# A change to a kernel

A Trainium2 kernel in raw Bass. Each change is traced through the code before it is run; then its result is given, and at the end why.

## The inputs

From the reference program:

~~~python
kernel_name = 'mk_gnn_resnorm_d4_gnn_r32_fb7b30'
~~~

The reference program's inputs, by name, type and shape:

~~~text
x: float32 [3125, 128]
src: int32 [103125]
dst: int32 [103125]
edge_attr_6: float32 [103125, 6]
edge_weight: float32 [103125]
L0_gnn_W1: float32 [128, 128]
L0_gnn_b1: float32 [128]
L0_gnn_W2: float32 [128, 128]
L0_gnn_b2: float32 [128]
L0_gnn_Wres: float32 [128, 128]
L0_gnn_bres: float32 [128]
L1_gnn_W1a: float32 [128, 128]
L1_gnn_b1a: float32 [128]
L1_gnn_W1b: float32 [128, 128]
L1_gnn_b1b: float32 [128]
L1_gnn_W2a: float32 [128, 128]
L1_gnn_b2a: float32 [128]
L1_gnn_W2b: float32 [128, 128]
L1_gnn_b2b: float32 [128]
L2_gnn_W: float32 [128, 128]
L2_gnn_bias: float32 [128]
L2_gnn_W_phi: float32 [128, 128]
L3_gnn_W: float32 [128, 128]
L3_gnn_b: float32 [128]
L3_gnn_We: float32 [6, 128]
L3_gnn_be: float32 [128]
~~~

## The kernel

This version passes the check below. Parts that the changes do not touch are left out, as marked.

~~~python
from contextlib import ExitStack
import concourse.bass as bass
from concourse import mybir
F32 = mybir.dt.float32
F16 = mybir.dt.float16
BF16 = mybir.dt.bfloat16
I32 = mybir.dt.int32
ALU = mybir.AluOpType
ACT = mybir.ActivationFunctionType
AX = mybir.AxisListType.X
NODES = 3125
EDGES = 103125
D = 128
NP = 125
NC = NODES // NP
SLOTS = 64
PAIRS = (NC + 1) // 2
BT4 = 4
BLOCK = 256
NBLK = -(-(EDGES + SLOTS) // BLOCK)
EP = NBLK * BLOCK
FE = 8
BATCH = 128 // FE
LO = 2 * NC
STEP_AT = (0, 32, 64, 96, NP)
STEPS = len(STEP_AT) - 1
BT = 4
UT = 2 * BT
UNITS = -(-NP // UT)
LAST_T = NP - UT * (UNITS - 1)
UNITS_TO = (4, 8, 12, UNITS)
PAIR_COLS = 128
SLOTS3 = 3
LAST_BANK = 6
SUM_BANK = 7
GRP = 4
GROUPS = -(-NC // GRP)
GCOL = GRP * NP
CG = 5
KCH = 5
W_KS = ((0, 12), (12, NC))
ROUNDS = 8
S8_REST = FE * (NC - BATCH)
EPS_LN = 1e-5
GAMMA = 0.1
EPS_STEP = 0.1
WEIGHT_MAX = 1000.0
X_MAX = 60.0
X_SCALE = 1024.0
L1_MAX = 1.0
TILES = EP // 128
ORDERED = -(-EDGES // 128)
ROUND_MAGIC = 1.5 * 2 ** 23
def chunks_of(g):
    return min(GRP, NC - GRP * g)
def layer_of(r):
    return [0, 1, 1, 2, 2, 2, 2, 3][r]
def build_program(nc, x, edge_pairs, edge_w, dst_blocks, edge_feats, w, out):
    ctx = ExitStack()
    with ctx:
        def sb(name, shape, dt=F32):
            return ctx.enter_context(nc.sbuf_tensor(name, shape, dt))
        def sem(name):
            return ctx.enter_context(nc.semaphore(name))
        count_mats = nc.dram_tensor("count_mats", (PAIRS, 128, NC * 2 * NP), F16).ap()
        weight_mats = nc.dram_tensor("weight_mats", (PAIRS, 128, NC * 2 * NP), F32).ap()
        table = nc.dram_tensor("edge_table", (EP, 3), F32).ap()
        ps = ctx.enter_context(nc.psum_tensor("ps", [128, 8, 512], F32))
# ... lines 69 to 71 left out
        sum0 = x_buf[:, 84:84 + PAIRS * 2 * NP]
        XT = sb("XT", [D, NODES])
        parts_even = sb("parts_even", [NP, 2, NC, D], F16)
        S8 = sb("S8", [NP, NC, FE])
        dinv = sb("dinv", [NP, NC])
        degr = sb("degr", [NP, NC])
        dval = sb("dval", [NP, NC + 1])
        eps_col = sb("eps_col", [128, 1])
        one_col = sb("one_col", [128, 1])
        inv_n = sb("inv_n", [NP, NC])
        self_hi = sb("self_hi", [NP, NC])
        self_lo = sb("self_lo", [NP, NC])
        Wn = {k: sb("sb_" + k, [D, D]) for k in ("L0_W1", "L0_W2", "L0_Wres", "L3_W")}
        WT = {k: sb("sbT_" + k, [D, D]) for k in ("L1_W1a", "L1_W1b", "L1_W2a", "L1_W2b", "L2_W", "L2_Wphi")}
# ... lines 86 to 90 left out
        bcol = sb("bcol", [D, 3])
        brow = sb("brow", [NP, 5, D])
        stats = sb("stats", [NP, 2, GRP, 6])
        mv = sb("mv", [NP, 2, GRP, 2])
        std = sb("std", [NP, 2, GRP])
        rstd = sb("rstd", [NP, 2, GRP])
        ptrf = sb("ptrf", [NP, NC])
        blkf = sb("blkf", [NP, NC])
        blki = sb("blki", [NP, NC], I32)
        ptr3 = sb("ptr3", [NP, NC], I32)
        ptr8 = sb("ptr8", [NP, NC], I32)
        flags = sb("flags", [128, 5])
        mode = sb("mode", [1, 1], I32)
        ARENA = 155520
        arena = sb("arena", [128, ARENA // 4])
        def at(off, parts, shape, dt=F32):
            size = 4 if dt in (F32, I32) else 2
            n = 1
            for s in shape:
                n *= s
            assert off % 4 == 0 and off + n * size <= ARENA, (off, shape)
            v = arena[0:parts, off // 4:off // 4 + -(-n * size // 4)]
            if dt != F32:
                v = v.bitcast(dt)[:, 0:n]
            names = "abcde"[:len(shape)]
            if len(shape) > 1:
                v = v.rearrange(f"p ({' '.join(names)}) -> p {' '.join(names)}",
                                **{names[i]: shape[i] for i in range(1, len(shape))})
            return v
        blk_first = at(82000, NBLK // BT4, [BT4], I32)
        blk_firstf = at(82016, NBLK // BT4, [BT4])
        blk_ones = at(82032, NBLK // BT4, [1], F16)
        node_no = at(75000, NBLK // BT4, [NC, NP], F16)
        before = at(0, NBLK // BT4, [BT4, NC, NP], F16)
        dblk = at(0, NP, [NC, BLOCK], I32)
        cmp2 = at(25600, NP, [NC, BLOCK])
        t_rows = at(51200, 128, [TILES, 3])
        t_pairs = at(60896, 128, [TILES, 2], I32)
        t_w = at(67360, 128, [TILES])
        sdw = at(51200, NP, [NC, SLOTS, 3])
        w_slots = at(0, NP, [NC, SLOTS])
        rec = [at(75000 + 6656 * i, NP, [NC + 1, SLOTS]) for i in range(5)]
        hiR, loR, w1R, w2R, cntR = rec
        w1h = at(70656, NP, [NC + 1, SLOTS], F16)
        raw_w = at(108280, D, [6, D])
        here = at(88000, 128, [ORDERED], I32)
        after = at(91232, 128, [ORDERED], I32)
        STG_C = NC * 2 * NP
# ... lines 139 to 141 left out
        STEP_MAX = max(z - a for a, z in zip(STEP_AT, STEP_AT[1:]))
# ... lines 143 to 155 left out
        RING = 4
# ... lines 157 to 161 left out
        Y = [at(108000 + 2048 * i, NP, [GRP, D]) for i in range(2)]
        Z = [at(112096 + 2048 * i, NP, [GRP, D]) for i in range(2)]
# ... lines 164 to 166 left out
        S8T = at(143328, 128, [2, NP])
        W8_by_chunk = at(144328, 128, [BATCH, D])
        g_hot = [at(12500 * i, 128, [NODES]) for i in range(2)]
        g_sum = at(25000, 128, [NODES])
        g_node = at(37500, 128, [NODES])
        g_pairs = at(50000, 128, [TILES, 2], I32)
        g_dst = at(56464, 128, [TILES])
        g_feats = at(59696, 128, [TILES, FE])
        g_rows = at(116192, NP, [NC, D])
        g_x = [at(85552 + 512 * i, 128, [D]) for i in range(2)]
        g_f8 = [at(86576 + 32 * i, 128, [FE]) for i in range(2)]
        g_idx = [at(86640 + 4 * i, 128, [1], I32) for i in range(2)]
        g_zero = at(86656, 128, [128])
        h_dram = nc.dram_tensor("h_rows", (NODES, D), F32).ap()
        def parts(r):
            return parts_odd if r % 2 else parts_even
        def rows32(r):
            if r % 2:
                return at(116192, NP, [NC, D])
            return parts_even[:, :, :, :].rearrange("p a c f -> p (a c f)").bitcast(F32).rearrange("p (c f) -> p c f", f=D)
        consts = sem("consts")
        x_in = sem("x_in")
        first_in = sem("first_in")
        w_in = sem("w_in")
        first_ps = sem("first_ps")
        blk_ok = sem("blk_ok")
        dblk_in = [sem(f"dblk_in{i}") for i in range(NC // CG)]
        ptr_ok = sem("ptr_ok")
        sd_in = [sem(f"sd_in{i}") for i in range(NC // CG)]
        attrs_in = [sem(f"attrs_in{i}") for i in range(3)]
        attrs_ok = sem("attrs_ok")
        w8_ps = sem("w8_ps")
        w8_ok = sem("w8_ok")
# ... lines 200 to 203 left out
        table_in = sem("table_in")
        table_ok = sem("table_ok")
        table_out = sem("table_out")
# ... lines 207 to 230 left out
        order_in = sem("order_in")
# ... lines 232 to 261 left out
        items = [(r, g, m) for r in range(1, ROUNDS) for g in range(GROUPS)
                 for m in ((0, 1) if layer_of(r) == 2 else (0,))]
        item_no = {it: i for i, it in enumerate(items)}
        SUMS_PAD = 5
        OUT_PAD = 4
        def by_mode(eng, fast, general):
            eng.wait_ge(mode_ok, 1)
            m = eng.value_load(mode[0:1, 0:1], min_val=0, max_val=384)
            with eng.If(m == 0):
                fast()
            with eng.Else():
                general()
        block = ctx.enter_context(nc.Block())
        @block.sync
        def _(sp):
            sp.dma_start(blk_first, dst_blocks[:, 0:1].rearrange("(p a) o -> p (a o)", a=BT4),
                         allow_slow_non_contiguous=True).then_inc(first_in, 16)
            sp.dma_start(t_pairs, edge_pairs.rearrange("(p t) c -> p t c", t=TILES)).then_inc(table_in, 16)
            sp.dma_start(t_w, edge_w.rearrange("(p t) -> p t", t=TILES)).then_inc(table_in, 16)
            sp.dma_start(Xn[:, :, :], x.rearrange("(p c) f -> p c f", c=NC)).then_inc(x_in, 16)
            for k, t in Wn.items():
                sp.dma_start(t[:, :], w[k]).then_inc(w_in, 16)
            for i, k in enumerate(WT):
                sp.dma_start(raw_w[:, i, :], w[k]).then_inc(w_in, 16)
            for i, k in enumerate(("L0_b1", "L1_b1a", "L1_b2a")):
                sp.dma_start(bcol[:, i:i + 1], w[k].rearrange("(d o) -> d o", o=1),
                             allow_slow_non_contiguous=True).then_inc(w_in, 16)
            for i, k in enumerate(("L0_b2", "L0_bres", "L1_b1b", "L1_b2b", "L2_bias")):
                sp.dma_start(brow[:, i, :], w[k].rearrange("(o d) -> o d", o=1).to_broadcast([NP, D])).then_inc(w_in, 16)
            sp.wait_ge(consts, 2)
            sp.dma_start(W8[0:1, :], w["L3_b"].rearrange("(o d) -> o d", o=1)).then_inc(w_in, 16)
            sp.dma_start(W8[2:FE, :], w["L3_We"]).then_inc(w_in, 16)
            sp.dma_start(be_row[:, :], w["L3_be"].rearrange("(o d) -> o d", o=1)).then_inc(w_in, 16)
            flat = dst_blocks.rearrange("a b -> (a b)")
            for i, t in enumerate((here, after)):
                sp.dma_start(t, flat[i:i + 128 * ORDERED].rearrange("(p t) -> p t", p=128)).then_inc(order_in, 16)
            sp.wait_ge(table_ok, 1)
            sp.dma_start(table.rearrange("(p t) c -> p t c", t=TILES), t_rows).then_inc(table_out, 16)
            def store_out(g):
                q = GROUPS * (ROUNDS - 1) + g
                sp.wait_ge(y_ready, g + 1)
                n = chunks_of(g)
                sp.dma_start(out.rearrange("(p c) f -> p c f", c=NC)[:, GRP * g:GRP * g + n, :],
                             Z[q % 2][:, 0:n, :]).then_inc(y_out[g % 2], 16)
            def stores():
                for g in range(GROUPS):
                    store_out(g)
                sp.wait_ge(y_out[0], 16 * ((GROUPS + 1) // 2))
                sp.wait_ge(y_out[1], 16 * (GROUPS // 2))
            def general():
                sp.dma_start(g_pairs, edge_pairs.rearrange("(p t) c -> p t c", t=TILES)).then_inc(g_in, 16)
                sp.dma_start(g_feats, edge_feats.rearrange("(p t) c -> p t c", t=TILES)).then_inc(g_in, 16)
                stores()
            def fast_loads():
                sp.sem_inc(stg_free, 2)
                with sp.Fori(0, PAIRS) as q:
                    sp.wait_ge(counts_out, UNITS * q + UNITS)
                    sp.dma_start(count_mats[bass.ds(q, 1)].rearrange("a p n -> (a p) n"),
                                 stg_all[:, bass.ds(q % 2, 1), 0:STG_C // 2].bitcast(F16).rearrange("p a n -> p (a n)")).then_inc(mats_out, 16)
                    sp.wait_ge(weights_out, UNITS * q + UNITS + OUT_PAD)
                    sp.dma_start(weight_mats[bass.ds(q, 1)].rearrange("a p n -> (a p) n"),
                                 stg_all[:, bass.ds(q % 2, 1), STG_C // 2:].rearrange("p a n -> p (a n)")).then_inc(mats_out, 16)
                    sp.wait_ge(mats_out, 32 * q + 32)
                    sp.sem_inc(stg_free, 1)
# ... lines 326 to 336 left out
                        sp.dma_start(ring_c[i % RING][:, 0:n, :, :].rearrange("p q k n -> p q (k n)"),
                                     count_mats[2 * g:2 * g + n].rearrange("q p n -> p q n")).then_inc(slot_in[i % RING], 16)
                stores()
            by_mode(sp, fast_loads, general)
        @block.gpsimd
        def _(pool):
            nc.gpsimd.iota(node_no, [[1, NC], [NC, NP]], base=-(NODES // 2), channel_multiplier=0,
                           allow_small_or_imprecise_dtypes=True)
            nc.gpsimd.memset(blk_ones, 1.0).then_inc(node_no_ok, 1)
            nc.gpsimd.memset(ident[:, :], 0.0)
            nc.gpsimd.memset(eps_col[:, :], EPS_LN)
            nc.gpsimd.memset(one_col[:, :], 1.0)
            nc.gpsimd.iota(dval[:, :], [[1, NC + 1]], base=0, channel_multiplier=NC,
                           allow_small_or_imprecise_dtypes=True)
            nc.gpsimd.iota(self_hi[:, :], [[0, NC]], base=0, channel_multiplier=1,
                           allow_small_or_imprecise_dtypes=True)
            nc.gpsimd.iota(self_lo[:, :], [[1, NC]], base=1, channel_multiplier=0,
                           allow_small_or_imprecise_dtypes=True)
            nc.gpsimd.memset(W8[:, :], 0.0).then_inc(consts, 1)
            pool.wait_ge(consts, 1)
            nc.gpsimd.affine_select(out=ident[:, :], in_=ident[:, :], compare_op=ALU.not_equal, fill=1.0,
                                    base=0, pattern=[[-1, 128]], channel_multiplier=1).then_inc(consts, 1)
            pool.wait_ge(blk_ok, 1)
            for c in range(NC):
                nc.gpsimd.indirect_dma_start(dblk[:, c, :], None, dst_blocks,
                                             bass.IndirectOffsetOnAxis(blki[:, c:c + 1], 0)).then_inc(dblk_in[c // CG], 16)
            table_v = table.rearrange("(a b) t -> a (b t)", b=SLOTS)
            pool.wait_ge(table_out, 16)
            for c in range(NC):
                if c % CG == 0:
                    pool.wait_ge(ptr_ok, c // CG + 1)
                nc.gpsimd.indirect_dma_start(sdw[:, c].rearrange("p s t -> p (s t)"), None, table_v,
                                             bass.IndirectOffsetOnAxis(ptr3[:, c:c + 1], 1)).then_inc(sd_in[c // CG], 16)
            nc.gpsimd.iota(slot_no, [[1, SLOTS]], base=0, channel_multiplier=0,
                           allow_small_or_imprecise_dtypes=True)
            nc.gpsimd.iota(iota_hi, [[1, 128]], base=0, channel_multiplier=0,
                           allow_small_or_imprecise_dtypes=True)
            nc.gpsimd.iota(iota_lo, [[1, LO]], base=0, channel_multiplier=0,
                           allow_small_or_imprecise_dtypes=True).then_inc(iotas, 1)
            def general():
                nc.gpsimd.iota(g_node, [[1, NC], [NC, NP]], base=0, channel_multiplier=0,
                               allow_small_or_imprecise_dtypes=True)
                nc.gpsimd.memset(g_zero, 0.0).then_inc(g_consts, 1)
                pool.wait_ge(g_in, 32)
                for r in range(ROUNDS):
                    if r:
                        pool.wait_ge(parts_ready, GROUPS * r)
                        pool.dma_start(h_dram.rearrange("(p c) f -> p c f", c=NC), g_rows).then_inc(g_stored, 16)
                        pool.wait_ge(g_stored, 16 * r)
                    with pool.Fori(0, TILES // 2) as i:
                        for j in range(2):
                            tile = TILES * r + 2 * i + j
                            pool.wait_ge(g_used, tile + TILES + 1)
                            nc.gpsimd.tensor_copy(g_idx[j], g_pairs[:, bass.ds(2 * i + j, 1), 0]).then_inc(g_idx_ok, 1)
                            pool.wait_ge(g_idx_ok, tile + 1)
                            pool.sem_inc(g_idx_seen, 1)
                            nc.gpsimd.indirect_dma_start(g_x[j], None, h_dram if r else x,
                                                         bass.IndirectOffsetOnAxis(g_idx[j], 0)).then_inc(g_x_in[j], 16)
            def fast():
                feats_v = edge_feats.rearrange("(a b) t -> a (b t)", b=SLOTS)
                for c in range(NC):
                    if c >= 3:
                        pool.wait_ge(attrs_ok, c - 2)
                    nc.gpsimd.indirect_dma_start(attrs[c % 3].rearrange("p s t -> p (s t)"), None, feats_v,
                                                 bass.IndirectOffsetOnAxis(ptr8[:, c:c + 1], 1)).then_inc(attrs_in[c % 3], 16)
            by_mode(pool, fast, general)
        @block.vector
        def _(dve):
            v = nc.vector
            chain = [0]
            def link(ins):
                ins.then_inc(dve_chain, 1)
                chain[0] += 1
                dve.wait_ge(dve_chain, chain[0])
            dve.wait_ge(first_in, 16)
            link(v.tensor_scalar(blk_firstf, blk_first, -float(NODES // 2), None, ALU.add))
            dve.wait_ge(node_no_ok, 1)
            for a in range(BT4):
                v.tensor_scalar(before[:, a], node_no, blk_firstf[:, a:a + 1], None, ALU.is_gt).then_inc(before_ok, 1)
            dve.wait_ge(table_in, 32)
            v.tensor_copy(t_rows[:, :, 0:2], t_pairs)
            v.tensor_copy(t_rows[:, :, 2], t_w).then_inc(table_ok, 1)
            d_c = dval[:, 0:NC].unsqueeze(2)
            dve.wait_ge(first_ps, 1)
            link(v.tensor_scalar(blkf[:, :], ps[0:NP, 0, 0:NC], -1.0, 0.0, ALU.add, ALU.max))
            v.tensor_copy(blki[:, :], blkf[:, :]).then_inc(blk_ok, 1)
            dve.wait_ge(consts, 2)
            dve.wait_ge(order_in, 32)
            link(v.memset(flags[:, :], 0.0))
            link(v.tensor_tensor(after, after, here, ALU.subtract))
            link(v.tensor_reduce(flags[:, 0:1], after, AX, ALU.min))
            link(v.tensor_scalar(flags[:, 0:1], flags[:, 0:1], 0.0, None, ALU.is_lt))
            dve.wait_ge(x_in, 16)
            link(v.tensor_reduce(flags[0:NP, 4:5], Xn[:, :, :].rearrange("p c f -> p (c f)"), AX, ALU.max,
                                 apply_absolute_value=True))
            link(v.tensor_scalar(flags[0:NP, 4:5], flags[0:NP, 4:5], X_MAX, None, ALU.is_gt))
            dve.wait_ge(round_ok, 1)
            v.scalar_tensor_tensor(parts_even[:, 1], Xn[:, :, :], X_SCALE, parts_even[:, 0], ALU.mult,
                                   ALU.subtract).then_inc(parts0_ok, 1)
            dve.wait_ge(wt_ps, len(WT))
            for i, k in enumerate(WT):
                src = ps[:, 4 + i // 4, (i % 4) * D:(i % 4) * D + D]
# ... lines 439 to 453 left out
            for i, k in enumerate(("L1_W1a", "L1_W1b", "L1_W2a", "L1_W2b")):
                v.tensor_reduce(l1_max[:, i:i + 1], WT[k][:, :], AX, ALU.max, apply_absolute_value=True)
            v.tensor_reduce(l1_max[:, 4:5], bcol[:, 1:3], AX, ALU.max, apply_absolute_value=True)
            link(v.tensor_reduce(l1_max[0:1, 5:6], brow[0:1, 2, :], AX, ALU.max, apply_absolute_value=True))
            link(v.tensor_reduce(flags[:, 3:4], l1_max, AX, ALU.max))
            link(v.tensor_scalar(flags[:, 3:4], flags[:, 3:4], L1_MAX, None, ALU.is_gt))
            for i in range(NC // CG):
                cs = slice(CG * i, CG * i + CG)
                dve.wait_ge(dblk_in[i], 16 * CG)
                link(v.tensor_tensor(cmp2[:, cs], dblk[:, cs], d_c[:, cs].to_broadcast([NP, CG, BLOCK]), ALU.is_lt))
                link(v.tensor_reduce(ptrf[:, cs], cmp2[:, cs], AX, ALU.add))
                link(v.scalar_tensor_tensor(ptrf[:, cs], blkf[:, cs], float(BLOCK), ptrf[:, cs], ALU.mult, ALU.add))
                link(v.tensor_scalar(ptrf[:, cs], ptrf[:, cs], float(EP - SLOTS), None, ALU.min))
                v.tensor_scalar(ptr3[:, cs], ptrf[:, cs], 3.0, None, ALU.mult)
                v.tensor_scalar(ptr8[:, cs], ptrf[:, cs], float(FE), None, ALU.mult).then_inc(ptr_ok, 1)
            last = SLOTS - 1
            v.memset(code_base[0:64], -2.0)
            v.memset(code_base[64:128], -1.0)
            for r_ in rec[:4]:
                v.memset(r_[:, NC, :], 0.0)
            v.tensor_copy(hiR[:, 0:NC, last], self_hi[:, :])
# ... lines 475 to 477 left out
            for i in range(NC // CG):
                cs = slice(CG * i, CG * i + CG)
                dve.wait_ge(sd_in[i], 16 * CG)
                source, weight = sdw[:, cs, 0:last, 0], sdw[:, cs, :, 2]
                hi, lo, w1, w2 = (r_[:, cs, 0:last] for r_ in rec[:4])
# ... lines 483 to 492 left out
                v.scalar_tensor_tensor(lo, lo, 1.0, cnt[:, :, 0:last], ALU.add, ALU.mult)
                v.tensor_copy(w1, w1h[:, cs, 0:last]).then_inc(rec_ok, 1)
            dve.wait_ge(rec_ok, NC // CG)
            v.tensor_reduce(flags[0:NP, 1:2], cntR[:, 0:NC, last], AX, ALU.max)
            link(v.tensor_reduce(flags[0:NP, 2:3], w_max, AX, ALU.max))
            link(v.tensor_scalar(flags[0:NP, 2:3], flags[0:NP, 2:3], WEIGHT_MAX, None, ALU.is_gt))
            v.tensor_reduce(flags[:, 0:1], flags[:, :], AX, ALU.max).then_inc(flag_ok, 1)
            v.tensor_reduce(S8[:, :, 0], cntR[:, 0:NC, :], AX, ALU.add)
            link(v.tensor_reduce(S8[:, :, 1], w_slots, AX, ALU.add))
            def degrees():
                link(v.tensor_scalar(inv_n[:, :], S8[:, :, 0], 1.0, None, ALU.max))
                link(v.reciprocal(inv_n[:, :], inv_n[:, :]))
                v.tensor_scalar(degr[:, :], S8[:, :, 1], 1.0, None, ALU.add).then_inc(deg_ok, 1)
            degrees()
            dve.wait_ge(flag_ps, 1)
# ... lines 508 to 511 left out
                def code(cols, wide):
                    return cols.rearrange("p q t j -> p (q t) j").unsqueeze(2).to_broadcast([128, n, wide // 2, 2])
                def numbers(row, wide):
                    return row.rearrange("p (a j) -> p a j", j=2).unsqueeze(1).to_broadcast([128, n, wide // 2, 2])
# ... lines 516 to 541 left out
            def split(r, g, n, src, general):
                if general:
                    if r and g == 0:
                        dve.wait_ge(g_stored, 16 * r)
                    v.tensor_copy(g_rows[:, GRP * g:GRP * g + n, :], src).then_inc(parts_ready, 1)
                    dve.wait_ge(parts_ready, GROUPS * r + g + 1)
                    return
                to = parts(r + 1)
                cs = slice(GRP * g, GRP * g + n)
                link(v.tensor_copy(to[:, 0, cs, :], src))
                v.tensor_tensor(to[:, 1, cs, :], src, to[:, 0, cs, :], ALU.subtract).then_inc(parts_ready, 1)
            def scaled(r, g, n, src, z, scale, general):
                if general:
                    link(v.tensor_tensor(z, src, scale, ALU.mult))
                    split(r, g, n, z, True)
                else:
                    v.tensor_tensor(rows32(r + 1)[:, GRP * g:GRP * g + n, :], src, scale, ALU.mult).then_inc(parts_ready, 1)
            def first_sum(q, general):
                r, g = divmod(q, GROUPS)
# ... lines 561 to 580 left out
                if layer_of(r) == 0:
                    v.tensor_tensor(t1, xt, pa, ALU.add).then_inc(t1_ready, 1)
                elif layer_of(r) == 1:
                    inv = inv_deg[:, g, 0:n]
# ... lines 585 to 596 left out
            def finish(q, general):
# ... lines 598 to 604 left out
                def bias(k):
                    return brow[:, k:k + 1, :].to_broadcast([NP, n, D])
# ... lines 607 to 613 left out
                elif r == 1:
                    if g >= 2:
                        dve.wait_ge(s3_done, q - 1)
                    v.tensor_tensor(y, pc, bias(2), ALU.add).then_inc(s2_read, 1)
                    dve.wait_ge(s2_read, q + 1)
                    v.tensor_scalar(y, y, 0.0, None, ALU.max).then_inc(v_ready, 1)
                    dve.wait_ge(v_ready, q + 1)
                    split(r, g, n, y, general)
                elif r == 2:
                    dve.wait_ge(s3_done, q - 1)
                    v.tensor_tensor(y, pc, bias(3), ALU.add).then_inc(s2_read, 1)
                    dve.wait_ge(s2_read, q + 1)
                    link(v.scalar_tensor_tensor(y, y, 0.0, xn, ALU.max, ALU.add))
# ... lines 627 to 630 left out
                elif layer_of(r) == 2:
                    cn = Cn[:, cs, :]
                    link(v.tensor_tensor(y, pb, scale, ALU.mult))
                    v.tensor_tensor(y, y, pc, ALU.add).then_inc(s2_read, 1)
                    dve.wait_ge(s2_read, q + 1)
                    v.tensor_tensor(y, y, bias(4), ALU.add).then_inc(pre_tanh, 1)
                    dve.wait_ge(tanh_ok, q - 3 * GROUPS + 1)
                    if r < 6:
                        v.scalar_tensor_tensor(cn, z, EPS_STEP, cn, ALU.mult, ALU.add).then_inc(v_ready, 1)
                        dve.wait_ge(v_ready, q + 1)
                        scaled(r, g, n, cn, z, scale, general)
# ... lines 642 to 647 left out
                else:
                    v.scalar_tensor_tensor(y, pc, 0.0, xn, ALU.max, ALU.add).then_inc(s2_read, 1)
                    dve.wait_ge(s2_read, q + 1)
                    if g >= 2:
                        dve.wait_ge(y_out[g % 2], 16 * (g // 2))
                    layer_norm(z, y, i, n).then_inc(y_ready, 1)
            def attributes(c):
                buf = attrs[c % 3]
                link(v.tensor_scalar(slot_used, slot_no, S8[:, c, 0:1], None, ALU.is_lt))
                dve.wait_ge(attrs_in[c % 3], 16 * (c // 3 + 1))
                link(v.tensor_tensor(buf, buf, slot_used.unsqueeze(2).to_broadcast([NP, SLOTS, FE]), ALU.mult))
                v.tensor_reduce(S8[:, c, 2:FE], buf[:, :, 2:FE].rearrange("p s f -> p f s"), AX, ALU.add).then_inc(attrs_ok, 1)
            def spread_w8():
                v.tensor_tensor(W8_by_chunk, W8_rep[:, :].unsqueeze(1).to_broadcast([128, BATCH, D]),
                                own_chunk[:, :].unsqueeze(2).to_broadcast([128, BATCH, D]), ALU.mult).then_inc(w8_ok, 1)
            def fast():
                dve.wait_ge(iotas, 1)
# ... lines 665 to 682 left out
            def general():
# ... lines 684 to 687 left out
                def one_hots(a, m):
                    with dve.Fori(0, TILES // 2) as i:
                        for j in range(2):
                            tile = bass.ds(2 * i + j, 1)
                            dve.wait_ge(g_used, TILES * a + 2 * i + j + 1)
                            if a == 0:
                                v.tensor_copy(g_f8[j], g_feats[:, tile, :].rearrange("p a f -> p (a f)"))
                            v.tensor_scalar(g_hot[j], g_node, g_dst[:, tile], g_feats[:, tile, m],
                                            ALU.is_equal, ALU.mult).then_inc(g_hot_ok, 1)
                def take(a, n_part):
                    dve.wait_ge(g_used, TILES * (a + 1) + 2)
                    for g in range(GROUPS):
                        n = chunks_of(g) * NP
                        ins = v.tensor_copy(g_sum[0:n_part, GCOL * g:GCOL * g + n], ps[0:n_part, g, 0:n])
                    ins.then_inc(g_taken, 1)
                    dve.wait_ge(g_taken, a + 1)
# ... lines 704 to 722 left out
            def count_again(path):
                def run():
                    at_branch = chain[0], lns[0]
                    path()
                    chain[0], lns[0] = at_branch
                return run
            by_mode(dve, count_again(fast), count_again(general))
        @block.scalar
        def _(act):
            s = nc.scalar
            for g in range(GROUPS):
                n = chunks_of(g) * NP
                act.wait_ge(xt_ps, g + 1)
                s.activation(XT[:, GCOL * g:GCOL * g + n], ps[:, 6 + g % 2, 0:n], ACT.Copy).then_inc(xt0_ok, 1)
            act.wait_ge(x_in, 16)
            s.activation(parts_even[:, 0], Xn[:, :, :], ACT.Copy, scale=X_SCALE).then_inc(round_ok, 1)
            for b in range(16):
                g, k = divmod(b, 4)
                n = min(4, PAIRS - 4 * g)
                act.wait_ge(col_ps, b + 1)
                src = ps[:, b % 4, 0:n * NP].rearrange("p (q t) -> p q t", t=NP).unsqueeze(3).to_broadcast([128, n, NP, 2])
                if k == 1:
# ... lines 745 to 748 left out
                ins.then_inc(col_ok, 1)
            act.wait_ge(deg_ok, 1)
            s.activation(degr[:, :], degr[:, :], ACT.Sqrt).then_inc(sq_ok, 1)
            def relu_bias(q):
                r, g = divmod(q, GROUPS)
                n = chunks_of(g) * NP
                act.wait_ge(s1_done, q + 1)
                if q >= 2:
                    act.wait_ge(s2_done, q - 1)
                s.activation(T2[q % 2][:, 0:n], ps[:, 2 + q % 2, 0:n], ACT.Relu if r == 0 else ACT.Identity,
                             bias=bcol[:, r:r + 1]).then_inc(t2_ready, 1)
            def columns(q):
                r, g = divmod(q, GROUPS)
                n = chunks_of(g) * NP
                act.wait_ge(s3_done, q + 1)
                s.activation(XT[:, GCOL * g:GCOL * g + n], ps[:, 6 + q % 2, 0:n], ACT.Copy).then_inc(xt_ready, 1)
            def fast():
                def sums_of(u, weight):
                    if u == UNITS - 1:
                        src = ps[:, LAST_BANK, 0:LAST_T * 2 * LO].rearrange("p (t m j) -> p m t j", t=LAST_T, j=2)
                    else:
                        bank = 2 * (u % SLOTS3)
                        src = ps[:, bank:bank + 2, :].rearrange("p b (t m j) -> p m (b t) j", t=BT, j=2)
                    return src[:, NC * weight:NC * weight + NC]
                def leave(q, odd, u):
                    n = 2 * (LAST_T if u == UNITS - 1 else UT)
                    cols = slice(2 * UT * u, 2 * UT * u + n)
                    act.wait_ge(sums_ok, UNITS * q + u + 1 + SUMS_PAD)
                    s.activation(stg_c[odd][:, :, cols].rearrange("p k (t j) -> p k t j", j=2), sums_of(u, 0),
                                 ACT.Copy).then_inc(counts_out, 1)
                    s.activation(stg_w[odd][:, :, cols].rearrange("p k (t j) -> p k t j", j=2), sums_of(u, 1),
                                 ACT.Copy).then_inc(weights_out, 1)
                def sum_out(q):
                    act.wait_ge(agg0_done, q + 3)
                    s.activation(sum0[:, bass.ds(q * (2 * NP), 2 * NP)].rearrange("p (j t) -> p j t", j=2),
                                 ps[:, SUM_BANK, 0:2 * NP].rearrange("p (t j) -> p j t", j=2), ACT.Copy,
                                 scale=1.0 / X_SCALE).then_inc(sum0_out, 1)
                def pair(q, odd, first=False):
                    act.wait_ge(stg_free, q + 1)
                    act.wait_ge(agg0_done, q + 1)
                    for u in range(UNITS):
                        leave(q, odd, u)
                    if not first:
                        sum_out(q - 1)
# ... lines 793 to 799 left out
            def general():
                act.wait_ge(deg_ok, 2)
                s.activation(degr[:, :], degr[:, :], ACT.Sqrt).then_inc(sq_ok, 1)
                after_build(True)
            def after_build(general):
                def take_degrees(g):
                    n = chunks_of(g) * NP
                    act.wait_ge(rep_ps, g + 1)
                    s.activation(inv_deg[:, g, 0:n], ps[:, g % 2, 0:n], ACT.Copy).then_inc(rep_ok, 1)
                if general:
# ... lines 810 to 812 left out
                for q in range(ROUNDS * GROUPS):
# ... lines 814 to 819 left out
                    if r == 7 and g == 0:
                        act.wait_ge(s8_ps, 1)
                        s.activation(S8T[:, 0, :], ps[:, 3, 0:NP], ACT.Copy)
                        s.activation(S8T[0:S8_REST, 1, :], ps[0:S8_REST, 3, NP:2 * NP], ACT.Copy).then_inc(s8_ok, 1)
                    if not general and 1 <= q and (q - 1) // GROUPS < 7:
                        columns(q - 1)
                    if layer_of(r) == 2:
                        act.wait_ge(pre_tanh, q - 3 * GROUPS + 1)
                        s.activation(Z[i][:, 0:n, :], Y[i][:, 0:n, :], ACT.Tanh).then_inc(tanh_ok, 1)
                    if r in (0, 2, 6, 7):
                        lns[0] += 1
                        act.wait_ge(var_ready, lns[0])
                        s.activation(std[:, i, 0:n], mv[:, i, 0:n, 1], ACT.Sqrt, bias=eps_col[0:NP, :]).then_inc(std_ready, 1)
                    if general and r < 6:
                        columns(q)
            by_mode(act, fast, general)
        @block.tensor
        def _(pe):
            t = nc.tensor
            for a in range(BT4):
                pe.wait_ge(before_ok, a + 1)
                for c in range(NC):
                    ins = t.matmul(ps[0:NP, 0, c:c + 1], before[:, a, c, :], blk_ones,
                                   start=(a == 0 and c == 0), stop=(a == BT4 - 1), skip_group_check=True)
            ins.then_inc(first_ps, 1)
            pe.wait_ge(consts, 2)
            pe.wait_ge(x_in, 16)
            for g in range(GROUPS):
                if g >= 2:
                    pe.wait_ge(xt0_ok, g - 1)
                for c in range(chunks_of(g)):
                    ins = t.transpose(ps[:, 6 + g % 2, c * NP:c * NP + NP], Xn[:, GRP * g + c, :], ident[0:NP, 0:NP])
                ins.then_inc(xt_ps, 1)
            pe.wait_ge(w_in, 16 * 21)
            for i, k in enumerate(WT):
                t.transpose(ps[:, 4 + i // 4, (i % 4) * D:(i % 4) * D + D], raw_w[:, i, :], ident[:, :]).then_inc(wt_ps, 1)
            for b in range(16):
                g, k = divmod(b, 4)
                if k == 0:
                    pe.wait_ge(rec_ok, -(-min(8 * g + 8, NC) // CG))
                if b >= 4:
                    pe.wait_ge(col_ok, b - 3)
                else:
                    pe.wait_ge(ptr_ok, 1)
                for j in range(min(4, PAIRS - 4 * g)):
                    q = 4 * g + j
# ... lines 866 to 931 left out
            def transposes(q):
                r, g = divmod(q, GROUPS)
                pe.wait_ge(v_ready, q + 1)
                if q >= 2:
                    pe.wait_ge(xt_ready, q - 1)
                for c in range(chunks_of(g)):
                    k = GRP * g + c
                    src = Y[q % 2][:, c, :] if r == 1 else Cn[:, k, :] if 3 <= r < 6 else Xn[:, k, :]
                    ins = t.transpose(ps[:, 6 + q % 2, c * NP:c * NP + NP], src, ident[0:NP, 0:NP])
                ins.then_inc(s3_done, 1)
            def need_parts(r, g, k_end):
                if g == 0:
                    if r == 0:
                        pe.wait_ge(parts0_ok, 1)
                    else:
                        pe.wait_ge(parts_ready, GROUPS * (r - 1) + -(-k_end // GRP))
# ... lines 948 to 968 left out
                def weight_steps(slot, m, ks):
                    for k in ks:
                        if n == GCOL:
                            rhs = slot[:, :, k - W_KS[m][0], :]
                        else:
                            rhs = slot[:, 0, k - W_KS[m][0], 0:2 * NP:2]
                        ins = t.matmul(o, xs[:, k, :], rhs, start=(k == 0), stop=(k == NC - 1))
                    return ins
                def earlier_1():
                    if q >= 1:
                        product1(q - 1)
                    if q >= 2 and (q - 2) // GROUPS < 7:
                        transposes(q - 2)
                def earlier_2():
                    if q >= 1:
                        product2(q - 1)
# ... lines 985 to 1022 left out
            def spread_degrees(g):
                if g >= 2:
                    pe.wait_ge(rep_ok, g - 1)
                for c in range(chunks_of(g)):
                    k = GRP * g + c
                    ins = t.matmul(ps[:, g % 2, c * NP:c * NP + NP], inv_n[:, k:k + 1].to_broadcast([NP, 128]),
                                   ident[0:NP, 0:NP], start=True, stop=True)
                ins.then_inc(rep_ps, 1)
            def spread_w8():
                t.matmul(ps[:, SUM_BANK, 0:D], eights[:, :], W8[:, :],
                         start=True, stop=True).then_inc(w8_ps, 1)
            def fast():
# ... lines 1035 to 1040 left out
                def sum_counts(q, odd, ks):
                    o = ps[:, SUM_BANK, 0:2 * NP]
                    for k in ks:
                        if k == 0:
                            pe.wait_ge(sum0_out, q + 1)
                        for j in range(2):
                            ins = t.matmul(o, parts_even[:, j, k, :], stg_c[odd][0:NP, k, :],
                                           start=(k == 0 and j == 0), stop=(k == NC - 1 and j == 1),
                                           skip_group_check=True)
                        if k == NC - 1:
                            ins.then_inc(agg0_done, 1)
                def places(u):
                    if u == UNITS - 1:
                        return [(LAST_BANK, 2 * LO, LAST_T)]
                    return [(2 * (u % SLOTS3) + i, PAIR_COLS, BT) for i in range(2)]
                def pair(q, odd, first=False):
                    for u in range(UNITS):
# ... lines 1058 to 1062 left out
                        for i, (bank, wide, n) in enumerate(places(u)):
                            for e in range(n):
                                o = wide * e
                                T = UT * u + BT * i + e - STEP_AT[step]
# ... lines 1067 to 1148 left out
_WEIGHTS = {
# ... lines 1150 to 1156 left out
def kernel(**inputs):
# ... lines 1158 to 1176 left out
    aps = {k: nc.dram_tensor("in_" + k, a.shape, mybir.dt.from_np(a.dtype), kind="ExternalInput").ap()
           for k, a in arrays.items()}
    out = nc.dram_tensor("out", (NODES, D), F32, kind="ExternalOutput").ap()
# ... lines 1180 to 1184 left out
~~~

## The check

Each version is built for the chip and then run in the instruction-level simulator with its race detector on. The run must end, and the outputs must be finite and agree with the reference within bounds. A version can fail by a data race, a semaphore race, a deadlock, NaN or inf, wrong values, a read of memory that it has not written, or a refusal by the build. The simulator fills memory that was never written with NaN and refuses most reads of bytes that still belong to an earlier tile.

## Change 1, to the kernel above

~~~diff
--- before.py
+++ after.py
@@ -5,6 +5,7 @@
 F16 = mybir.dt.float16
 BF16 = mybir.dt.bfloat16
 I32 = mybir.dt.int32
+U32 = mybir.dt.uint32
 ALU = mybir.AluOpType
 ACT = mybir.ActivationFunctionType
 AX = mybir.AxisListType.X
@@ -15,9 +16,12 @@
 NC = NODES // NP
 SLOTS = 64
 PAIRS = (NC + 1) // 2
-BT4 = 4
+BT4 = 5
 BLOCK = 256
-NBLK = -(-(EDGES + SLOTS) // BLOCK)
+WIN = BT4 * BLOCK
+NBLK = BT4 * -(-(EDGES + SLOTS) // WIN)
+FIND = 8
+FINDS = -(-NC // FIND)
 EP = NBLK * BLOCK
 FE = 8
 BATCH = 128 // FE
@@ -75,7 +79,7 @@
         S8 = sb("S8", [NP, NC, FE])
         dinv = sb("dinv", [NP, NC])
         degr = sb("degr", [NP, NC])
-        dval = sb("dval", [NP, NC + 1])
+        dval = sb("dval", [NP, FINDS * FIND])
         eps_col = sb("eps_col", [128, 1])
         one_col = sb("one_col", [128, 1])
         inv_n = sb("inv_n", [NP, NC])
@@ -95,16 +99,16 @@
         std = sb("std", [NP, 2, GRP])
         rstd = sb("rstd", [NP, 2, GRP])
         ptrf = sb("ptrf", [NP, NC])
-        blkf = sb("blkf", [NP, NC])
-        blki = sb("blki", [NP, NC], I32)
+        win_at = sb("win_at", [NP, 1])
+        win_ati = sb("win_ati", [NP, 1], I32)
         ptr3 = sb("ptr3", [NP, NC], I32)
         ptr8 = sb("ptr8", [NP, NC], I32)
-        flags = sb("flags", [128, 5])
+        flags = sb("flags", [128, 6])
         mode = sb("mode", [1, 1], I32)
         ARENA = 155520
         arena = sb("arena", [128, ARENA // 4])
         def at(off, parts, shape, dt=F32):
-            size = 4 if dt in (F32, I32) else 2
+            size = 4 if dt in (F32, I32, U32) else 2
             n = 1
             for s in shape:
                 n *= s
@@ -118,12 +122,13 @@
                                 **{names[i]: shape[i] for i in range(1, len(shape))})
             return v
         blk_first = at(82000, NBLK // BT4, [BT4], I32)
-        blk_firstf = at(82016, NBLK // BT4, [BT4])
-        blk_ones = at(82032, NBLK // BT4, [1], F16)
-        node_no = at(75000, NBLK // BT4, [NC, NP], F16)
-        before = at(0, NBLK // BT4, [BT4, NC, NP], F16)
-        dblk = at(0, NP, [NC, BLOCK], I32)
-        cmp2 = at(25600, NP, [NC, BLOCK])
+        blk_firstf = at(82032, NBLK // BT4, [BT4])
+        blk_ones = at(82064, NBLK // BT4, [1], F16)
+        node_no = at(75000, NBLK // BT4, [NP], F16)
+        before = at(18000, NBLK // BT4, [BT4, NP], F16)
+        win_i = at(20000, NP, [WIN], I32)
+        win = at(26000, NP, [WIN + FINDS * FIND])
+        found = at(32000, NP, [FINDS, FIND], U32)
         t_rows = at(51200, 128, [TILES, 3])
         t_pairs = at(60896, 128, [TILES, 2], I32)
         t_w = at(67360, 128, [TILES])
@@ -190,7 +195,7 @@
         w_in = sem("w_in")
         first_ps = sem("first_ps")
         blk_ok = sem("blk_ok")
-        dblk_in = [sem(f"dblk_in{i}") for i in range(NC // CG)]
+        win_in = sem("win_in")
         ptr_ok = sem("ptr_ok")
         sd_in = [sem(f"sd_in{i}") for i in range(NC // CG)]
         attrs_in = [sem(f"attrs_in{i}") for i in range(3)]
@@ -278,25 +283,16 @@
                          allow_slow_non_contiguous=True).then_inc(first_in, 16)
             sp.dma_start(t_pairs, edge_pairs.rearrange("(p t) c -> p t c", t=TILES)).then_inc(table_in, 16)
             sp.dma_start(t_w, edge_w.rearrange("(p t) -> p t", t=TILES)).then_inc(table_in, 16)
+            flat = dst_blocks.rearrange("a b -> (a b)")
+            for i, t in enumerate((here, after)):
+                sp.dma_start(t, flat[i:i + 128 * ORDERED].rearrange("(p t) -> p t", p=128)).then_inc(order_in, 16)
             sp.dma_start(Xn[:, :, :], x.rearrange("(p c) f -> p c f", c=NC)).then_inc(x_in, 16)
-            for k, t in Wn.items():
-                sp.dma_start(t[:, :], w[k]).then_inc(w_in, 16)
-            for i, k in enumerate(WT):
-                sp.dma_start(raw_w[:, i, :], w[k]).then_inc(w_in, 16)
-            for i, k in enumerate(("L0_b1", "L1_b1a", "L1_b2a")):
-                sp.dma_start(bcol[:, i:i + 1], w[k].rearrange("(d o) -> d o", o=1),
-                             allow_slow_non_contiguous=True).then_inc(w_in, 16)
-            for i, k in enumerate(("L0_b2", "L0_bres", "L1_b1b", "L1_b2b", "L2_bias")):
-                sp.dma_start(brow[:, i, :], w[k].rearrange("(o d) -> o d", o=1).to_broadcast([NP, D])).then_inc(w_in, 16)
+            sp.wait_ge(table_ok, 1)
+            sp.dma_start(table.rearrange("(p t) c -> p t c", t=TILES), t_rows).then_inc(table_out, 16)
             sp.wait_ge(consts, 2)
             sp.dma_start(W8[0:1, :], w["L3_b"].rearrange("(o d) -> o d", o=1)).then_inc(w_in, 16)
             sp.dma_start(W8[2:FE, :], w["L3_We"]).then_inc(w_in, 16)
             sp.dma_start(be_row[:, :], w["L3_be"].rearrange("(o d) -> o d", o=1)).then_inc(w_in, 16)
-            flat = dst_blocks.rearrange("a b -> (a b)")
-            for i, t in enumerate((here, after)):
-                sp.dma_start(t, flat[i:i + 128 * ORDERED].rearrange("(p t) -> p t", p=128)).then_inc(order_in, 16)
-            sp.wait_ge(table_ok, 1)
-            sp.dma_start(table.rearrange("(p t) c -> p t c", t=TILES), t_rows).then_inc(table_out, 16)
             def store_out(g):
                 q = GROUPS * (ROUNDS - 1) + g
                 sp.wait_ge(y_ready, g + 1)
@@ -340,13 +336,15 @@
             by_mode(sp, fast_loads, general)
         @block.gpsimd
         def _(pool):
-            nc.gpsimd.iota(node_no, [[1, NC], [NC, NP]], base=-(NODES // 2), channel_multiplier=0,
+            nc.gpsimd.iota(node_no, [[NC, NP]], base=-(NODES // 2), channel_multiplier=0,
                            allow_small_or_imprecise_dtypes=True)
             nc.gpsimd.memset(blk_ones, 1.0).then_inc(node_no_ok, 1)
             nc.gpsimd.memset(ident[:, :], 0.0)
             nc.gpsimd.memset(eps_col[:, :], EPS_LN)
             nc.gpsimd.memset(one_col[:, :], 1.0)
-            nc.gpsimd.iota(dval[:, :], [[1, NC + 1]], base=0, channel_multiplier=NC,
+            nc.gpsimd.iota(dval[:, :], [[1, FINDS * FIND]], base=0, channel_multiplier=NC,
+                           allow_small_or_imprecise_dtypes=True)
+            nc.gpsimd.iota(win[:, WIN:], [[1, FINDS * FIND]], base=0, channel_multiplier=NC,
                            allow_small_or_imprecise_dtypes=True)
             nc.gpsimd.iota(self_hi[:, :], [[0, NC]], base=0, channel_multiplier=1,
                            allow_small_or_imprecise_dtypes=True)
@@ -357,14 +355,13 @@
             nc.gpsimd.affine_select(out=ident[:, :], in_=ident[:, :], compare_op=ALU.not_equal, fill=1.0,
                                     base=0, pattern=[[-1, 128]], channel_multiplier=1).then_inc(consts, 1)
             pool.wait_ge(blk_ok, 1)
-            for c in range(NC):
-                nc.gpsimd.indirect_dma_start(dblk[:, c, :], None, dst_blocks,
-                                             bass.IndirectOffsetOnAxis(blki[:, c:c + 1], 0)).then_inc(dblk_in[c // CG], 16)
+            nc.gpsimd.indirect_dma_start(win_i, None, dst_blocks.rearrange("(a b) c -> a (b c)", b=BT4),
+                                         bass.IndirectOffsetOnAxis(win_ati[:, :], 1)).then_inc(win_in, 16)
             table_v = table.rearrange("(a b) t -> a (b t)", b=SLOTS)
             pool.wait_ge(table_out, 16)
             for c in range(NC):
-                if c % CG == 0:
-                    pool.wait_ge(ptr_ok, c // CG + 1)
+                if c % FIND == 0:
+                    pool.wait_ge(ptr_ok, c // FIND + 1)
                 nc.gpsimd.indirect_dma_start(sdw[:, c].rearrange("p s t -> p (s t)"), None, table_v,
                                              bass.IndirectOffsetOnAxis(ptr3[:, c:c + 1], 1)).then_inc(sd_in[c // CG], 16)
             nc.gpsimd.iota(slot_no, [[1, SLOTS]], base=0, channel_multiplier=0,
@@ -413,19 +410,30 @@
             dve.wait_ge(node_no_ok, 1)
             for a in range(BT4):
                 v.tensor_scalar(before[:, a], node_no, blk_firstf[:, a:a + 1], None, ALU.is_gt).then_inc(before_ok, 1)
+            d_c = dval[:, 0:NC].unsqueeze(2)
+            dve.wait_ge(first_ps, 1)
+            link(v.tensor_scalar(win_at[:, :], ps[0:NP, 0, 0:1], -1.0, 0.0, ALU.add, ALU.max))
+            link(v.tensor_scalar(win_at[:, :], win_at[:, :], float(NBLK - BT4), float(BLOCK), ALU.min, ALU.mult))
+            v.tensor_copy(win_ati[:, :], win_at[:, :]).then_inc(blk_ok, 1)
             dve.wait_ge(table_in, 32)
             v.tensor_copy(t_rows[:, :, 0:2], t_pairs)
             v.tensor_copy(t_rows[:, :, 2], t_w).then_inc(table_ok, 1)
-            d_c = dval[:, 0:NC].unsqueeze(2)
-            dve.wait_ge(first_ps, 1)
-            link(v.tensor_scalar(blkf[:, :], ps[0:NP, 0, 0:NC], -1.0, 0.0, ALU.add, ALU.max))
-            v.tensor_copy(blki[:, :], blkf[:, :]).then_inc(blk_ok, 1)
             dve.wait_ge(consts, 2)
+            dve.wait_ge(win_in, 16)
+            link(v.tensor_copy(win[:, 0:WIN], win_i))
+            for i in range(FINDS):
+                cs = slice(FIND * i, min(FIND * i + FIND, NC))
+                n = cs.stop - cs.start
+                link(v.max_index(found[:, i, :], dval[:, FIND * i:FIND * i + FIND], win))
+                link(v.tensor_scalar(ptrf[:, cs], found[:, i, 0:n], win_at[:, :], float(EP - SLOTS), ALU.add, ALU.min))
+                v.tensor_scalar(ptr3[:, cs], ptrf[:, cs], 3.0, None, ALU.mult)
+                v.tensor_scalar(ptr8[:, cs], ptrf[:, cs], float(FE), None, ALU.mult).then_inc(ptr_ok, 1)
             dve.wait_ge(order_in, 32)
             link(v.memset(flags[:, :], 0.0))
             link(v.tensor_tensor(after, after, here, ALU.subtract))
             link(v.tensor_reduce(flags[:, 0:1], after, AX, ALU.min))
             link(v.tensor_scalar(flags[:, 0:1], flags[:, 0:1], 0.0, None, ALU.is_lt))
+            v.tensor_tensor(flags[0:NP, 5:6], win[:, WIN - 1:WIN], dval[:, NC:NC + 1], ALU.is_lt)
             dve.wait_ge(x_in, 16)
             link(v.tensor_reduce(flags[0:NP, 4:5], Xn[:, :, :].rearrange("p c f -> p (c f)"), AX, ALU.max,
                                  apply_absolute_value=True))
@@ -457,15 +465,6 @@
             link(v.tensor_reduce(l1_max[0:1, 5:6], brow[0:1, 2, :], AX, ALU.max, apply_absolute_value=True))
             link(v.tensor_reduce(flags[:, 3:4], l1_max, AX, ALU.max))
             link(v.tensor_scalar(flags[:, 3:4], flags[:, 3:4], L1_MAX, None, ALU.is_gt))
-            for i in range(NC // CG):
-                cs = slice(CG * i, CG * i + CG)
-                dve.wait_ge(dblk_in[i], 16 * CG)
-                link(v.tensor_tensor(cmp2[:, cs], dblk[:, cs], d_c[:, cs].to_broadcast([NP, CG, BLOCK]), ALU.is_lt))
-                link(v.tensor_reduce(ptrf[:, cs], cmp2[:, cs], AX, ALU.add))
-                link(v.scalar_tensor_tensor(ptrf[:, cs], blkf[:, cs], float(BLOCK), ptrf[:, cs], ALU.mult, ALU.add))
-                link(v.tensor_scalar(ptrf[:, cs], ptrf[:, cs], float(EP - SLOTS), None, ALU.min))
-                v.tensor_scalar(ptr3[:, cs], ptrf[:, cs], 3.0, None, ALU.mult)
-                v.tensor_scalar(ptr8[:, cs], ptrf[:, cs], float(FE), None, ALU.mult).then_inc(ptr_ok, 1)
             last = SLOTS - 1
             v.memset(code_base[0:64], -2.0)
             v.memset(code_base[64:128], -1.0)
@@ -730,6 +729,15 @@
         @block.scalar
         def _(act):
             s = nc.scalar
+            for k, t in Wn.items():
+                act.dma_start(t[:, :], w[k]).then_inc(w_in, 16)
+            for i, k in enumerate(WT):
+                act.dma_start(raw_w[:, i, :], w[k]).then_inc(w_in, 16)
+            for i, k in enumerate(("L0_b1", "L1_b1a", "L1_b2a")):
+                act.dma_start(bcol[:, i:i + 1], w[k].rearrange("(d o) -> d o", o=1),
+                              allow_slow_non_contiguous=True).then_inc(w_in, 16)
+            for i, k in enumerate(("L0_b2", "L0_bres", "L1_b1b", "L1_b2b", "L2_bias")):
+                act.dma_start(brow[:, i, :], w[k].rearrange("(o d) -> o d", o=1).to_broadcast([NP, D])).then_inc(w_in, 16)
             for g in range(GROUPS):
                 n = chunks_of(g) * NP
                 act.wait_ge(xt_ps, g + 1)
@@ -838,9 +846,7 @@
             t = nc.tensor
             for a in range(BT4):
                 pe.wait_ge(before_ok, a + 1)
-                for c in range(NC):
-                    ins = t.matmul(ps[0:NP, 0, c:c + 1], before[:, a, c, :], blk_ones,
-                                   start=(a == 0 and c == 0), stop=(a == BT4 - 1), skip_group_check=True)
+                ins = t.matmul(ps[0:NP, 0, 0:1], before[:, a, :], blk_ones, start=(a == 0), stop=(a == BT4 - 1))
             ins.then_inc(first_ps, 1)
             pe.wait_ge(consts, 2)
             pe.wait_ge(x_in, 16)
~~~

### Trace

1. The diff, hunk by hunk.
 - A name `U32` is added.
 - `BT4` goes 4 to 5; `WIN`, `FIND`, `FINDS` are added; `NBLK` becomes a multiple of 5.
 - `dval` grows to `FINDS * FIND` columns.
 - `blkf` and `blki` give way to `win_at` and `win_ati`; `flags` gets a sixth column; `at` accepts U32.
 - Arena views `blk_firstf`, `blk_ones`, `node_no`, `before` move or shrink; `dblk` and `cmp2` go; `win_i`, `win`, `found` arrive.
 - Semaphore list `dblk_in` becomes one `win_in`.
 - Sync queue: the order loads and the table store move earlier; 18 weight loads leave.
 - Pool: smaller iota, a new iota into `win[:, WIN:]`, one indirect gather instead of 25, `ptr_ok` groups of 8.
 - Vector: window position, `max_index` search and a new flag replace the compare loop.
 - Scalar queue: the 18 weight loads arrive.
 - Tensor: one column per `a` in bank 0.

2. The sizes. `EDGES + SLOTS` is 103189. Before, NBLK = ceil(103189/256) = 404, EP = 103424, TILES = 808. After, WIN = 1280, ceil(103189/1280) = 81, NBLK = 405, EP = 103680, TILES = 810. ORDERED stays 806. NBLK // BT4 is 81 partitions. TILES // 2 = 405, so the tile loops in pairs still cover all tiles.

3. Window position. With `before[:, a]` of 81 × 125, five matmuls into `ps[0:NP, 0, 0:1]` run start at a=0 and stop at a=4. `before_ok` reaches 5 and the last wait is 5. `first_ps` gives the count, which Vector turns into min(max(count-1,0),400)·256. The greatest offset is 102400, and 102400 + 1280 = 103680 = EP, so the gather stays in bounds. `win_ati` is read after `blk_ok`, and its source is linked. This place is sound.

4. Search. `win[:, WIN:]` is written by the Pool iota, before the `memset(W8...)` that raises `consts`. Vector waits `consts` 2 and `win_in` 16 before `link(v.tensor_copy(win[:, 0:WIN], win_i))`. `found` is [4, 8] uint32, and each `max_index` is linked before its reader. The last trip has cs = 24:25, n = 1. `dval` has 32 columns, so the slice 24:32 exists. The sentinels mean that every value occurs somewhere. Nodes beyond the window are meant for flag column 5, which compares `win[:, WIN - 1:WIN]` with the next partition's first node; it follows the linked memset of `flags`. No fault appears there.

5. Semaphore counts. `ptr_ok` receives 4 increments; Pool waits 1, 2, 3, 4 at c = 0, 8, 16, 24. Tensor's `pe.wait_ge(ptr_ok, 1)` is met. `w_in`: 4+6+3+5 = 18 on Scalar plus 3 on Sync gives 21, against `16 * 21`.

6. Could the reordered waits form a cycle? Sync waits `table_ok` before the W8 loads. Vector raises `table_ok` after `first_ps`, which needs `before_ok` and Pool's `node_no_ok`, neither of which needs Sync beyond `first_in`. Vector's later wait on `win_in` needs Pool past `consts` 1 and `blk_ok`; both come earlier. Pool's `table_out` follows `table_ok`. No cycle is found.

7. New arena spans. `blk_first` 82000 to 82020, `blk_firstf` 82032 to 82052, `blk_ones` 82064 to 82066. `before` 18000 to 19250, `win_i` 20000 to 25120, `win` 26000 to 31248, `found` 32000 to 32128. These are mutually disjoint. Some arena views are left out, so other neighbours cannot be checked.

8. Views the diff leaves in place but which scale with TILES. Does 810 still fit the fixed offsets?
 - `t_rows = at(51200, 128, [TILES, 3])`: 810·12 = 9720 bytes, ending at 60920. `t_pairs` starts at 60896. Before, 808·12 = 9696 ended at exactly 60896. The overlap is 24 bytes.
 - `t_pairs = at(60896, 128, [TILES, 2], I32)`: 810·8 = 6480, ending at 67376. `t_w` starts at 67360. Before, 808·8 = 6464 ended at exactly 67360. The overlap is 16 bytes.
 - `t_w` ends at 67360 + 3240 = 70600.
 The assertion in `at` checks only alignment and ARENA, so it refuses none of these.

9. Who writes bytes 67360 to 67376 of each partition? `sp.dma_start(t_pairs, ...)` writes pairs 808 and 809 there, and the next line, `sp.dma_start(t_w, ...)`, writes weights 0 to 3 there. Both increment `table_in`, and nothing waits between them. Does the common queue order them? The Trainium skill's page on DMA bandwidth and descriptors says that two DMAs through one engine are not ordered in their writes, and that nothing orders DMAs across the 16 engines; the completion semaphore is the only ordering. Thus two unordered writes meet on the same bytes in all 128 partitions, on every run.

10. Consequence for values. After `dve.wait_ge(table_in, 32)`, either two pairs or four weights per partition hold the other's bits. `t_rows[:, :, 0:2]` copies float bits as integer ids, or the weights copy takes integer bits. In the likely landing order, two edges in each partition that holds real edges there lose source and destination. Wrong values would follow if the conflict were not reported.

11. The 24-byte overlap of `t_rows` and `t_pairs`. The Vector copy reads the first three pairs early and writes rows 808 and 809 late. In that copy the output trails into its own input; this is secondary to step 9.

12. The general path shows the same: `g_pairs` ends at 50000 + 6480 = 56480, past `g_dst` at 56464; `g_dst` ends at 59704, past `g_feats` at 59696; `g_feats` ends at 59696 + 25920 = 85616, past `g_x` at 85552. The `g_pairs` and `g_feats` loads are themselves disjoint.

13. Remaining views: `here` and `after` use ORDERED and still fit (88000 + 3224 = 91224, below 91232). `sdw` ends at 70400, and its gathers wait for `table_out`, hence for all reads of the table views. Bodies of `kernel` and `fast` are left out in part and are not guessed at.

14. Weighing. The window search, its counts and its waits hold. The growth of TILES from 808 to 810 breaks the exactly packed table views, and the loads of `t_pairs` and `t_w` write common bytes with no wait between them. That is met at the start of the kernel on every schedule, ahead of the wrong edges it causes. The forecast is a data race, with wrong values as the next possibility.

Verdict before the run: it fails with a data race (chance of passing: 4 in 100).

### Result

The version failed with a data race.

~~~text
RaceCondition: Single-core race (core 0)
WRITE(arena) without proper synchronization with prior op WRITE(arena) that updates table_in to 16, but this WRITE only waited on table_in >= 0. Both are SDMA packets (numbered per (queue, engine) ring, over the whole run, in the order their producers registered them): prior is packets on HWDGE queue of SP (qSPDynamicHW) engines 0,1,2,3,4,5,6,7,8,9,10,11,12,13,14,15 (#1 on engine 0); current is packets on HWDGE queue of SP (qSPDynamicHW) engines 0,1,2,3,4,5,6,7,8,9,10,11,12,13,14,15 (#2 on engine 0): same ring (engine 0), but no packet from #1 up to (not including) #2 carries DMB or WB, and a  [cut]
Prior Instruction I-53 :  SP DMACopy out=[dt.int32@arena_set+15224:[[38880, 128], [1, 1620]]] in=[dt.int32@in_edge_pairs_set:[[1620, 128], [1, 1620]]] queue=qSPDynamicHW mode=Copy oob_is_err=True cce_op=AluOpType.bypass single_packet=False ant_dge_precooked=True  update:S[table_in]+=16
Current Instruction I-54 :  SP DMACopy out=[dt.float32@arena_set+16840:[[38880, 128], [1, 810]]] in=[dt.float32@in_edge_w_set:[[810, 128], [1, 810]]] queue=qSPDynamicHW mode=Copy oob_is_err=True cce_op=AluOpType.bypass single_packet=False ant_dge_precooked=True  update:S[table_in]+=16
~~~

## Trying a fix

Steps 8 and 9 found this: I-53 loads `t_pairs` and I-54 loads `t_w`, both adding to `table_in`, with rows now 1620 and 810 long. Their bases 15224 and 16840 leave 1616 elements. The patch also mends steps 11 and 12. The message is cut.

~~~diff
--- before.py
+++ after.py
@@ -131,6 +131,6 @@
         found = at(32000, NP, [FINDS, FIND], U32)
         t_rows = at(51200, 128, [TILES, 3])
-        t_pairs = at(60896, 128, [TILES, 2], I32)
-        t_w = at(67360, 128, [TILES])
+        t_pairs = at(60920, 128, [TILES, 2], I32)
+        t_w = at(67400, 128, [TILES])
         sdw = at(51200, NP, [NC, SLOTS, 3])
         w_slots = at(0, NP, [NC, SLOTS])
@@ -176,11 +176,11 @@
         g_node = at(37500, 128, [NODES])
         g_pairs = at(50000, 128, [TILES, 2], I32)
-        g_dst = at(56464, 128, [TILES])
-        g_feats = at(59696, 128, [TILES, FE])
+        g_dst = at(56480, 128, [TILES])
+        g_feats = at(59720, 128, [TILES, FE])
         g_rows = at(116192, NP, [NC, D])
-        g_x = [at(85552 + 512 * i, 128, [D]) for i in range(2)]
-        g_f8 = [at(86576 + 32 * i, 128, [FE]) for i in range(2)]
-        g_idx = [at(86640 + 4 * i, 128, [1], I32) for i in range(2)]
-        g_zero = at(86656, 128, [128])
+        g_x = [at(85640 + 512 * i, 128, [D]) for i in range(2)]
+        g_f8 = [at(86664 + 32 * i, 128, [FE]) for i in range(2)]
+        g_idx = [at(86728 + 4 * i, 128, [1], I32) for i in range(2)]
+        g_zero = at(86736, 128, [128])
         h_dram = nc.dram_tensor("h_rows", (NODES, D), F32).ap()
         def parts(r):
~~~

`t_rows`, `t_pairs` and `t_w` now meet at 60920 and 67400, and `t_w` ends at 70640, below `w1h` at 70656. The general views stay disjoint and end at 87248. No wait or count changes. The remaining risk is a left-out view that also depends on 808 tiles, or a fault in the new window search or in the earlier loads that the first race hid. Chance of passing: 82 in 100.

The patched version passed the check.

The run confirms that the moved table views end the conflict and that no fault hidden behind it shows in the check; the patched version was not run on a chip. The patch cures the fault: no wait is added, and no part of the change is given up. Only 16 bytes stay free between `t_w` and `w1h`. The try says that the general views stay disjoint, but before the patch they overlapped, as step 12 shows; the patch makes them disjoint. The hunks were tested together, so the moves of the general views are not proven by themselves.

## Why change 1 failed

The deciding rule, in the message and in the Trainium skill's DMA page, is that a shared queue or ring does not order two DMAs' writes. In the kernel that passes first, `t_pairs` ended at 67360 exactly, where `t_w` starts, so the same two loads were disjoint and needed no order.

A chip would be harmed too: whichever write lands last destroys two pairs or four weights per partition before Vector reads both views.

The trace in hindsight. Step 8 decided it by recomputing the view ends for TILES = 810, and step 9 named the two loads and the missing wait that the message reports.

The result settles step 9. The wrong values of step 10 and the overlaps of steps 11 and 12 were not run to a report. The patched version has none of those overlaps: `t_rows` ends at 60920, where `t_pairs` starts; `g_pairs` ends at 56480, where `g_dst` starts; `g_dst` ends at 59720, where `g_feats` starts; and `g_feats` ends at 85640, where `g_x` starts. Steps 7 and 13 leave some views open, since their lines are left out.

To carry over. When a change to a block count alters a derived size such as TILES, recompute the end of every view at a hand-written offset that uses it, including views the diff does not touch. Where two views then overlap and both must hold their data at once, one destroys part of the other even with a wait between the writes. If both are written by DMAs with no completion wait between them, the writes race as well, since a shared queue does not order them.
